# A change to a kernel

A Trainium2 kernel in Tile for eight cores. Each change is traced through the code before it is run; then its result is given, and at the end why.

## The inputs

From the reference program:

~~~python
kernel_name = 'mk_xattn_ffn_d1_seqx_r4_129f37'
~~~

The reference program's inputs, by name, type and shape, before any split over the cores:

~~~text
x: bfloat16 [4, 512, 512]
ctx_1024: bfloat16 [4, 512, 256]
L0_xattn_Wq: bfloat16 [128, 256]
L0_xattn_bq: bfloat16 [128]
L0_xattn_Wk: bfloat16 [128, 256]
L0_xattn_bk: bfloat16 [128]
L0_ffn_gate_cp: bfloat16 [8134]
L0_ffn_up_cp: bfloat16 [8134]
L0_ffn_down_cp: bfloat16 [8134]
~~~

## The kernel

This version passes the check below.

~~~python
import contextlib
import math
import ml_dtypes
import numpy as np
import concourse.bass as bass
from concourse import mybir
from concourse.kernels.custom_comms.operand import DstId, remote_transfer
from concourse.libnrt import (
    TRN2_NUM_CORES_PER_NODE,
    PhysicalAddress,
    get_dma_mask_from_physical,
    logical_to_physical_core_id,
)
BF = mybir.dt.bfloat16
F32 = mybir.dt.float32
U8 = mybir.dt.uint8
U32 = mybir.dt.uint32
I32 = mybir.dt.int32
ACT = mybir.ActivationFunctionType
ALU = mybir.AluOpType
AX = mybir.AxisListType
N_CTRL = 8134
N_FLAT = 1048576
INTER = 2048
HID = 512
SIZES = (3, 3, 3, 3, 3, 1)
NG = len(SIZES)
MW = 8
END_W = 2
MD = 20
CATMULL = ((0.0, -0.5, 1.0, -0.5), (1.0, 0.0, -2.5, 1.5), (0.0, 0.5, 2.0, -1.5), (0.0, 0.0, -0.5, 0.5))
def input_shard_spec():
    return {
        "x": (("core_a", "core_b"), "hbm", None),
        "ctx_1024": (("core_a", "core_b"), None, None),
    }
def _taylor(k, x):
    p = np.polynomial.polynomial.Polynomial(CATMULL[k])
    return np.stack([(p.deriv(d) if d else p)(x) / math.factorial(d) for d in range(4)], 0)
def _tables():
    bf = ml_dtypes.bfloat16
    t = np.linspace(0.0, N_CTRL - 1.0, N_FLAT, dtype=np.float64)
    tw = t.reshape(INTER, HID)
    cw = np.floor(tw[:, 0]).astype(np.int64)
    nw = np.floor(tw).astype(np.int64) - cw[:, None]
    dw = tw[:, 0] - cw
    perm = np.argsort(dw, kind="stable")
    L = np.zeros((HID, NG, 32))
    lsum = np.zeros((NG, 128))
    nodes_g, slots_g = [], []
    pos = 0
    for g, s in enumerate(SIZES):
        rows = perm[pos : pos + 128 * s]
        pos += 128 * s
        lo, hi = nw[rows].min(0), nw[rows].max(0)
        nodes, slots = [], []
        for q in range(4):
            h, used = 128 * q, 0
            while h < 128 * q + 128:
                e = h + 1
                while lo[h] == hi[h] and e < 128 * q + 128 and lo[e] == hi[e] == lo[h]:
                    e += 1
                m = e - h
                if m <= 4:
                    nd = np.arange(h, e)
                else:
                    c = (np.cos(np.pi * (np.arange(4)[::-1] + 0.5) / 4) / np.cos(np.pi / 8) + 1) / 2 * (m - 1)
                    nd = h + np.unique(np.round(c).astype(int))
                xs = np.arange(h, e, dtype=np.float64)
                for a in range(len(nd)):
                    v = np.ones(m)
                    for b in range(len(nd)):
                        if b != a:
                            v *= (xs - nd[b]) / (nd[a] - nd[b])
                    assert v.sum() > 0.2
                    L[h:e, g, used + a] = v / v.sum()
                    lsum[g, 32 * q + used + a] = v.sum()
                nodes += list(nd)
                slots += list(range(32 * q + used, 32 * q + used + len(nd)))
                used += len(nd)
                h = e
            assert used <= 32
        nodes_g.append(np.array(nodes))
        slots_g.append(np.array(slots))
    gw = np.zeros((8, MW, 3, 4, 2, 2, 128))
    maskw = np.zeros((8, 128, 256), np.uint8)
    tabs = np.zeros((8, 128, 4), np.uint32)
    tabc = np.zeros((8, 128, 32), np.float32)
    group_of = [g for g, s in enumerate(SIZES) for _ in range(s)]
    for r in range(8):
        for tl in range(2):
            tile = 2 * r + tl
            rows = perm[tile * 128 : tile * 128 + 128]
            nodes, slots = nodes_g[group_of[tile]], slots_g[group_of[tile]]
            center = dw[rows].mean()
            n = nw[rows][:, nodes]
            lo = n.min(0)
            assert (n.max(0) - lo).max() <= 1
            maskw[r, slots, tl * 128 : tl * 128 + 128] = (n - lo).T
            for side in range(2):
                seg = lo + side
                x = center + t[nodes] - seg
                for m in range(MW):
                    for k in range(4):
                        sel = seg + k == m
                        co = _taylor(k, x) * sel
                        for v, o in enumerate((0, -1, END_W)):
                            gw[r, min(max(m + o, 0), MW - 1), v, :, tl, side, slots] += (co * lsum[group_of[tile], slots]).T
            start = np.clip(cw[rows] - 1, 0, N_CTRL - MW)
            tabs[r, :, tl] = start
            sh = cw[rows] - 1 - start
            assert sh.min() >= -1
            assert set(sh[sh > 0]) <= {END_W}
            for d in range(4):
                for v, m in enumerate((sh == 0, sh == -1, sh > 0)):
                    tabc[r, :, 12 * tl + 4 * v + d] = m * (dw[rows] - center) ** d
    th = t.reshape(HID, INTER)
    cd = np.floor(th[:, 0]).astype(np.int64)
    dd = th[:, 0] - cd
    ti = t[:INTER][perm]
    lo = np.floor(ti).astype(np.int64)
    nd_ = np.floor(th).astype(np.int64)[:, perm] - cd[:, None] - lo[None]
    assert nd_.min() >= 0 and nd_.max() <= 1
    gd = np.zeros((MD, 4, 16, 2, 128))
    for side in range(2):
        seg = lo + side
        x = 0.5 + ti - seg
        for k in range(4):
            co = _taylor(k, x)
            for m in range(MD):
                gd[m, :, :, side, :] += (co * (seg + k == m)).reshape(4, 16, 128)
    maskd = np.zeros((8, 128, 16, 64), np.uint8)
    end_d = 0
    for r in range(8):
        hs = np.arange(64 * r, 64 * r + 64)
        maskd[r] = nd_[hs].reshape(64, 16, 128).transpose(2, 1, 0)
        start = np.clip(cd[hs] - 1, 0, N_CTRL - MD)
        tabs[r, :64, 2] = start
        sh = cd[hs] - 1 - start
        assert sh.min() >= -1
        for v, m in enumerate((sh == 0, sh == -1, sh > 0)):
            tabc[r, :64, 24 + v] = m
        if sh.max() > 0:
            end_d = int(sh.max())
            assert (sh > 0).sum() == 1
        for d in range(4):
            tabc[r, :64, 27 + d] = (dd[hs] - 0.5) ** d
    return dict(
        L=np.ascontiguousarray(L.reshape(4, 128, NG * 32).transpose(1, 0, 2)).astype(bf),
        gw=gw.reshape(8, MW * 12, 4, 128).astype(bf),
        maskw=maskw,
        tabs=np.ascontiguousarray(tabs.transpose(1, 0, 2)),
        tabc=tabc,
        gd=gd.reshape(MD * 4, 32, 128).astype(bf),
        maskd=maskd.reshape(8, 128, 1024),
        ident=np.eye(128).astype(bf),
        end_d=end_d,
        group_of=group_of,
    )
def _routes(node_id_4):
    phys = [logical_to_physical_core_id(lg, node_id_4, trn_type="TRN2") for lg in range(TRN2_NUM_CORES_PER_NODE)]
    res = {}
    for lg, ps in enumerate(phys):
        first = lg - lg % 8
        masks = [get_dma_mask_from_physical(p, phys[first]) for p in phys[first : first + 8]]
        res[ps] = (lg % 8, phys[first], masks[lg % 8], [sum(bin(m).count("1") for m in part) for part in (masks[1:4], masks[4:])])
    return res
def kernel(tc, ins, outs):
    nc = tc.nc
    T = _tables()
    cst = {k: nc.inline_tensor(T[k], name="tbl_" + k) for k in ("L", "gw", "maskw", "tabs", "tabc", "gd", "maskd", "ident")}
    vpid = nc.vector.partition_id()
    ET_ = mybir.EngineType
    with tc.sbuf_pool(name="sb", bufs=1) as sb, tc.psum_pool(name="ps", bufs=1) as ps:
        with tc.manual_schedule(engines={ET_.PE, ET_.DVE, ET_.Activation, ET_.Pool}), contextlib.ExitStack() as stack:
            _body(tc, ins, outs, T, cst, vpid, sb, ps, stack)
def _body(tc, ins, outs, T, cst, vpid, sb, ps, stack):
    nc = tc.nc
    group_of = T["group_of"]
    out = outs[0]
    n_arms = TRN2_NUM_CORES_PER_NODE * (1 if _routes(0) == _routes(1) else 4)
    eps = 1e-5
    ED = T["end_d"]
    def bank(b, dtype=F32):
        return ps.tile([128, 512 if dtype == F32 else 1024], dtype, name="bank" + b, tag="bank" + b)
    def one(ap):
        return ap.rearrange("a p f -> (a p) f")
    def sem_dep(dma, g):
        tc.add_manual_dep(dma.ins, g.ins.name, mybir.DependencyInfo(mybir.DependencyClass.Sync, mybir.DependencyReason.DATA), reason="pace")
    cmine = sb.tile([128, 2, 2, 128], BF, name="cmine")
    call = sb.tile([128, 8, 2, 2, 128], BF, name="call")
    dmine = sb.tile([128, 1024], BF, name="dmine")
    dall = sb.tile([128, 8, 16, 64], BF, name="dall")
    omine = sb.tile([128, 2, 512], BF, name="omine")
    oall = sb.tile([128, 8, 2, 512], BF, name="oall")
    tabs8 = sb.tile([128, 8, 4], U32, name="tabs8")
    nc.gpsimd.dma_start(out=tabs8[:], in_=cst["tabs"][:, :, :])
    cc = stack.enter_context(tc.collective(replica_groups=[list(range(8))], shared_outs=[call[:], dall[:], oall[:]], sems=8))
    ctx = sb.tile([128, 4, 256], BF, name="ctx")
    nc.sync.dma_start(out=ctx[:], in_=ins["ctx_1024"].rearrange("a (q p) c -> p (a q) c", p=128))
    ident = sb.tile([128, 128], BF, name="ident")
    nc.scalar.dma_start(out=ident[:], in_=cst["ident"][:, :])
    x = sb.tile([128, 2, 512], BF, name="x")
    xin = ins["x"].rearrange("a (t p) d -> p (a t) d", p=128)
    wqk = sb.tile([128, 2, 256], BF, name="wqk")
    bqk = sb.tile([128, 2], BF, name="bqk")
    nc.sync.dma_start(out=wqk[:, 1], in_=ins["L0_xattn_Wk"][:, :])
    nc.scalar.dma_start(out=wqk[:, 0], in_=ins["L0_xattn_Wq"][:, :])
    nc.sync.dma_start(out=x[:, 0], in_=xin[:, 0])
    nc.scalar.preload_act_table_set("natural_log_exp_and_others")
    nc.sync.dma_start(out=x[:, 1], in_=xin[:, 1])
    nc.sync.dma_start(out=bqk[:, 1:2], in_=ins["L0_xattn_bk"].rearrange("(p o) -> p o", o=1))
    nc.sync.dma_start(out=bqk[:, 0:1], in_=ins["L0_xattn_bq"].rearrange("(p o) -> p o", o=1))
    Lc = sb.tile([128, 4, NG * 32], BF, name="Lc")
    gd = sb.tile([80, 32, 128], BF, name="gd")
    def load_gd(q):
        return nc.sync.dma_start(out=gd[:, q * 8 : q * 8 + 8], in_=cst["gd"][:, q * 8 : q * 8 + 8, :])
    pid = nc.sync.partition_id()
    gw = sb.tile([MW * 12, 4, 128], BF, name="gw")
    nc.sync.dma_start(out=gw[:], in_=one(cst["gw"][bass.ds(pid, 1), :, :, :].rearrange("a p w r -> a p (w r)")).rearrange("p (w r) -> p w r", w=4))
    tabc = sb.tile([128, 32], F32, name="tabc")
    nc.sync.dma_start(out=tabc[:], in_=one(cst["tabc"][bass.ds(pid, 1), :, :]))
    nc.sync.dma_start(out=Lc[:], in_=cst["L"][:, :, :])
    maskw = sb.tile([128, 256], U8, name="maskw")
    nc.sync.dma_start(out=maskw[:], in_=one(cst["maskw"][bass.ds(pid, 1), :, :]))
    load_gd(0)
    warm = sb.tile([128, 512], BF, name="warm")
    nc.vector.memset(warm[:], 0.0)
    onesm = sb.tile([128, 1], BF, name="onesm")
    nc.vector.memset(onesm[:], 1.0 / HID)
    epst = sb.tile([128, 1], F32, name="epst")
    nc.vector.memset(epst[:], eps)
    mhalf = sb.tile([128, 2], F32, name="mhalf")
    nc.vector.memset(mhalf[:], -0.5)
    tab = sb.tile([128, 4], U32, name="tab")
    nc.vector.tensor_copy(tab[:], tabs8[:, bass.ds(vpid, 1), :].rearrange("p a k -> p (a k)"))
    rawW = sb.tile([128, 2, 2, MW], BF, name="rawW")
    rawD = sb.tile([64, 1 + MD + ED], BF, name="rawD")
    gs = []
    for tl in range(2):
        for w, nm in enumerate(("L0_ffn_gate_cp", "L0_ffn_up_cp")):
            gs.append(nc.gpsimd.indirect_dma_start(
                out=rawW[:, tl, w, :], out_offset=None,
                in_=ins[nm].rearrange("(n o) -> n o", o=1),
                in_offset=bass.IndirectOffsetOnAxis(ap=tab[:, tl : tl + 1], axis=0)))
    uW = sb.tile([128, 2, 2, MW * 12], BF, name="uW")
    uD = sb.tile([64, MD, 4], BF, name="uD")
    def w_coef(tl):
        nc.gpsimd.tensor_tensor(
            out=uW[:, tl].rearrange("p w (m k) -> p (w m) k", k=12),
            in0=rawW[:, tl].rearrange("p w m -> p (w m)").unsqueeze(2).to_broadcast([128, 2 * MW, 12]),
            in1=tabc[:, 12 * tl : 12 * tl + 12].unsqueeze(1).to_broadcast([128, 2 * MW, 12]), op=ALU.mult)
    gs.append(nc.gpsimd.indirect_dma_start(
        out=rawD[:, 1 : 1 + MD], out_offset=None,
        in_=ins["L0_ffn_down_cp"].rearrange("(n o) -> n o", o=1),
        in_offset=bass.IndirectOffsetOnAxis(ap=tab[:64, 2:3], axis=0)))
    w_coef(0)
    w_coef(1)
    sem_dep(load_gd(1), gs[1])
    maskd = sb.tile([128, 1024], U8, name="maskd")
    ld = nc.sync.dma_start(out=maskd[:], in_=one(cst["maskd"][bass.ds(pid, 1), :, :]))
    sem_dep(ld, gs[3])
    load_gd(2)
    load_gd(3)
    def fix(raw, n, e, sel, nm):
        p, a, b = raw.shape[:3]
        nc.gpsimd.tensor_copy(raw[:, :, :, 0:1], raw[:, :, :, 1:2])
        nc.gpsimd.tensor_copy(raw[:, :, :, 1 + n :], raw[:, :, :, n : n + 1].to_broadcast([p, a, b, e]))
        parts = []
        for v, o in enumerate((1, 0, 1 + e)):
            t = sb.tile([p, a, b, n], BF, name=f"fix{nm}{v}")
            nc.gpsimd.tensor_tensor(out=t[:], in0=raw[:, :, :, o : o + n], in1=sel(v).unsqueeze(2).unsqueeze(3).to_broadcast([p, a, b, n]), op=ALU.mult)
            parts.append(t)
        for t in parts[1:]:
            nc.gpsimd.tensor_tensor(out=parts[0][:], in0=parts[0][:], in1=t[:], op=ALU.add)
        return parts[0]
    wd = fix(rawD[:].unsqueeze(1).unsqueeze(1), MD, ED, lambda v: tabc[:64, 24 + v : 25 + v], "d")
    nc.gpsimd.tensor_tensor(
        out=uD[:], in0=wd[:, 0, 0, :].unsqueeze(2).to_broadcast([64, MD, 4]),
        in1=tabc[:64, 27:31].unsqueeze(1).to_broadcast([64, MD, 4]), op=ALU.mult)
    w_ps = bank("S")
    def spin(n, w_ps=w_ps):
        for _ in range(n):
            nc.tensor.matmul(w_ps[:], lhsT=warm[:, :128], rhs=warm[:], start=True, stop=True)
    spin(5)
    nc.tensor.matmul(w_ps[:, :320], lhsT=warm[:, :128], rhs=warm[:, :320], start=True, stop=True)
    cT = [sb.tile([128, 512], BF, name=f"cT{c}") for c in range(2)]
    wT = sb.tile([128, 512], BF, name="wT")
    mv1 = sb.tile([128, 2, 2], F32, name="mv1")
    rs1 = sb.tile([128, 2], F32, name="rs1")
    st1 = sb.tile([128, 2, 6], F32, name="st1")
    for c in range(2):
        cT_ps = bank(("Z0", "Z1")[c], BF)
        for q in range(4):
            nc.tensor.transpose(cT_ps[:, q * 128 : q * 128 + 128], ctx[:, q, c * 128 : c * 128 + 128], ident[:])
        (nc.vector.tensor_copy, nc.scalar.copy)[c](cT[c][:], cT_ps[:, :512])
    nc.vector.bn_stats(st1[:, 0], x[:, 0])
    wT_ps = bank("M", BF)
    for w in (1, 0):
        for c in range(2):
            nc.tensor.transpose(wT_ps[:, (w * 2 + c) * 128 : (w * 2 + c) * 128 + 128], wqk[:, w, c * 128 : c * 128 + 128], ident[:])
    spin(1)
    nc.vector.tensor_copy(wT[:], wT_ps[:, :512])
    nc.vector.bn_stats(st1[:, 1], x[:, 1])
    qk_ps = [bank("A0"), bank("A1"), bank("T"), bank("Z2")]
    for w, ps_, lo, hi in ((1, qk_ps[1], 0, 256), (1, qk_ps[3], 256, 512), (0, qk_ps[0], 0, 128), (0, qk_ps[2], 128, 512)):
        for c in range(2):
            nc.tensor.matmul(ps_[:, : hi - lo], lhsT=wT[:, (w * 2 + c) * 128 : (w * 2 + c) * 128 + 128], rhs=cT[c][:, lo:hi], start=c == 0, stop=c == 1)
    for t in range(2):
        nc.vector.bn_aggr(mv1[:, t], st1[:, t])
    qT = [sb.tile([128, 128], BF, name="qT0"), sb.tile([128, 384], BF, name="qT1")]
    kT = [sb.tile([128, 256], BF, name=f"kT{c}") for c in range(2)]
    tn = [sb.tile([128, 512], BF, name=f"tn{t}") for t in range(2)]
    def norm1(t):
        nc.vector.tensor_scalar(out=tn[t][:], in0=x[:, t], scalar1=mv1[:, t, 0:1], scalar2=rs1[:, t : t + 1], op0=ALU.subtract, op1=ALU.mult)
    nc.scalar.activation(kT[0][:], qk_ps[1][:, :256], ACT.Identity, bias=bqk[:, 1:2])
    nc.vector.tensor_scalar(out=kT[1][:], in0=qk_ps[3][:, :256], scalar1=bqk[:, 1:2], scalar2=None, op0=ALU.add)
    lnv = sb.tile([128, 2], F32, name="lnv")
    nc.scalar.activation(lnv[:], mv1[:, :, 1], ACT.Ln, bias=epst[:])
    nc.scalar.activation(rs1[:], lnv[:], ACT.Exp, scale=-0.5)
    nc.vector.tensor_scalar(out=qT[0][:], in0=qk_ps[0][:, :128], scalar1=bqk[:, 0:1], scalar2=None, op0=ALU.add)
    nc.scalar.activation(qT[1][:], qk_ps[2][:, :384], ACT.Identity, bias=bqk[:, 0:1])
    norm1(0)
    norm1(1)
    tT = sb.tile([128, 4, 256], BF, name="tT")
    xT = sb.tile([128, 4, 256], BF, name="xT")
    E = sb.tile([128, 4, 512], BF, name="E")
    ET = sb.tile([128, 4, 512], BF, name="ET")
    nmax = sb.tile([128, 4], F32, name="nmax")
    rsum = sb.tile([128, 4], F32, name="rsum")
    rinv = sb.tile([128, 4], F32, name="rinv")
    x2T = sb.tile([128, 4, 256], BF, name="x2T")
    sq = sb.tile([128, 4, 256], BF, name="sq")
    xps = {"t": None, "x": None}
    def xtrans(src, nm, bk):
        xps[nm] = bank(bk, BF)
        for q in range(4):
            for t in range(2):
                nc.tensor.transpose(xps[nm][:, q * 256 + t * 128 : q * 256 + t * 128 + 128], src(t)[:, q * 128 : q * 128 + 128], ident[:])
    def xevac(dst, nm, half, copy):
        hs = slice(half * 512, half * 512 + 512)
        copy(dst[:].rearrange("p q l -> p (q l)")[:, hs], xps[nm][:, hs])
    eb, tb, mb = {}, {}, {}
    def energy(q):
        eb[q] = bank(("A1", "A0", "S", "M")[q])
        for c in range(2):
            nc.tensor.matmul(eb[q][:, c * 256 : c * 256 + 256], lhsT=qT[0][:] if q == 0 else qT[1][:, q * 128 - 128 : q * 128], rhs=kT[c][:], start=c == 0, stop=c == 1, skip_group_check=True)
    def emax(q):
        nc.vector.tensor_reduce(out=nmax[:, q : q + 1], in_=eb[q][:], axis=AX.X, op=ALU.max, negate=True)
    def eexp(q):
        nc.scalar.activation(E[:, q], eb[q][:], ACT.Exp, bias=nmax[:, q : q + 1], accum_out=rsum[:, q : q + 1])
    def erec(a, b):
        nc.vector.reciprocal(rinv[:, a:b], rsum[:, a:b])
    def transp(q):
        tb[q] = bank(("T", "A1", "A0", "Z1")[q], BF)
        for j in range(4):
            nc.tensor.transpose(tb[q][:, j * 128 : j * 128 + 128], E[:, q, j * 128 : j * 128 + 128], ident[:])
    def tevac(q, copy=None):
        (copy or nc.scalar.copy)(ET[:, q, :], tb[q][:, :512])
    hs = [slice(0, 128), slice(128, 256)]
    def xmul(q, t):
        if t == 0:
            mb[q, t] = bank(("Z0", "T")[q % 2])[:, :128]
        else:
            if q == 0:
                mb["late"] = bank("Z0")
            mb[q, t] = mb["late"][:, q * 128 : q * 128 + 128]
        for j in range(4):
            nc.tensor.matmul(mb[q, t], lhsT=ET[:, q, j * 128 : j * 128 + 128], rhs=tT[:, j, hs[t]], start=j == 0 and (t == 0 or q == 0), stop=j == 3, skip_group_check=True)
    def xadd(q, t):
        nc.vector.scalar_tensor_tensor(out=x2T[:, q, hs[t]], in0=mb[q, t], scalar=rinv[:, q : q + 1], in1=xT[:, q, hs[t]], op0=ALU.mult, op1=ALU.add)
    def square(q, t, eng):
        eng.tensor_tensor(out=sq[:, q, hs[t]], in0=x2T[:, q, hs[t]], in1=x2T[:, q, hs[t]], op=ALU.mult)
    zb = {}
    def total(k, q, t):
        nc.tensor.matmul(zb[t, k][:, 384:385], lhsT=(sq if k else x2T)[:, q, hs[t]], rhs=onesm[:], start=False, stop=q == 3, skip_group_check=True)
    def zmul(q, t):
        if q % 2 == 0:
            zb[t, q // 2] = bank({(0, 0): "A1", (0, 1): "A0", (1, 0): "M", (1, 1): "S"}[t, q // 2])
        lo = (q % 2) * 192
        nc.tensor.matmul(zb[t, q // 2][:, lo : lo + 192], lhsT=x2T[:, q, hs[t]], rhs=Lc[:, q, :], start=q % 2 == 0, stop=q % 2 == 1, skip_group_check=True)
    uT = sb.tile([MW * 12, 2, 256], BF, name="uT")
    uDT = sb.tile([80, 64], BF, name="uDT")
    utb = []
    def w_trans(tl, bk):
        if tl == 0:
            utb.append(bank(bk, BF))
        for w in range(2):
            nc.tensor.transpose(utb[0][: MW * 12, tl * 256 + w * 128 : tl * 256 + w * 128 + 128], uW[:, tl, w], ident[:])
    def uTevac():
        nc.scalar.copy(uT[:].rearrange("p t i -> p (t i)"), utb[0][: MW * 12, :512])
    cps = []
    def w_mul(b0, b1):
        cps.extend([bank(b0), bank(b1)])
        for side in range(2):
            for tl in range(2):
                nc.tensor.matmul(cps[side][:, tl * 256 : tl * 256 + 256], lhsT=gw[:, tl * 2 + side, :], rhs=uT[:, tl], start=True, stop=True)
    def w_left():
        nc.scalar.copy(cmine[:].rearrange("p t w i -> p (t w i)"), cps[0][:])
    def w_sel():
        nc.vector.copy_predicated(cmine[:], maskw[:].rearrange("p (t i) -> p t i", t=2).unsqueeze(2).to_broadcast([128, 2, 2, 128]), cps[1][:].rearrange("p (t w i) -> p t w i", t=2, w=2))
        cc.remote_dma_broadcast_einops(call[:].rearrange("p r t w i -> p r (t w i)"), cmine[:].rearrange("p t w i -> p (t w i)"), remote_sem=cc.sems[0], repeat="R p f -> S p R f")
        cc.wait_inc(cc.sems[0], 16, acquire=[call[:]])
    uDT_ps = []
    def d_trans(bk):
        uDT_ps.append(bank(bk, BF))
        nc.tensor.transpose(uDT_ps[0][:80, :64], uD[:].rearrange("p m d -> p (m d)"), ident[:64, :64])
    def d_tevac():
        nc.vector.tensor_copy(uDT[:], uDT_ps[0][:80, :64])
    dps = {}
    def d_mul(half, side, bk):
        dps[half, side] = bank(bk)
        if True:
            for t8 in range(8):
                nc.tensor.matmul(dps[half, side][:, t8 * 64 : t8 * 64 + 64], lhsT=gd[:, (half * 8 + t8) * 2 + side, :], rhs=uDT[:], start=True, stop=True)
    def d_left(half):
        nc.scalar.copy(dmine[:, half * 512 : half * 512 + 512], dps[half, 0][:])
    def d_sel(half):
        sl = slice(half * 512, half * 512 + 512)
        nc.vector.copy_predicated(dmine[:, sl], maskd[:, sl], dps[half, 1][:])
        cc.remote_dma_broadcast_einops(dall[:, :, half * 8 : half * 8 + 8, :].rearrange("p r t h -> p r (t h)"), dmine[:, sl], remote_sem=cc.sems[1 + half], repeat="R p f -> S p R f")
        cc.wait_inc(cc.sems[1 + half], 16, acquire=[dall[:, :, half * 8 : half * 8 + 8, :]])
    vcp, scp = nc.vector.tensor_copy, nc.scalar.copy
    xtrans(lambda t: x[:, t], "x", "Z0")
    energy(0)
    emax(0)
    xevac(xT, "x", 0, scp)
    xevac(xT, "x", 1, scp)
    energy(1)
    energy(2)
    energy(3)
    xtrans(lambda t: tn[t], "t", "Z2")
    emax(1)
    eexp(0)
    emax(2)
    eexp(1)
    xevac(tT, "t", 0, vcp)
    transp(0)
    w_trans(0, "Z1")
    eexp(2)
    transp(1)
    w_trans(1, "Z1")
    tevac(0, vcp)
    xevac(tT, "t", 1, vcp)
    emax(3)
    uTevac()
    transp(2)
    tevac(1)
    tevac(2, vcp)
    nm = [sb.tile([128, 1], F32, name=f"nm{t}") for t in range(2)]
    msq = [sb.tile([128, 1], F32, name=f"msq{t}") for t in range(2)]
    var = [sb.tile([128, 1], F32, name=f"var{t}") for t in range(2)]
    rstd = [sb.tile([128, 1], F32, name=f"rstd{t}") for t in range(2)]
    diag = sb.tile([128, 2, 128], BF, name="diag")
    Zs = sb.tile([128, 2, NG, 4, 32], BF, name="Zs")
    Z = sb.tile([128, NG, 256], BF, name="Z")
    def moments(t):
        nc.scalar.activation(msq[t][:], zb[t, 0][:, 384:385], ACT.Square)
        nc.vector.tensor_scalar(out=nm[t][:], in0=zb[t, 0][:, 384:385], scalar1=-1.0, scalar2=None, op0=ALU.mult)
        nc.vector.scalar_tensor_tensor(out=var[t][:], in0=zb[t, 1][:, 384:385], scalar=eps, in1=msq[t][:], op0=ALU.add, op1=ALU.subtract)
        nc.gpsimd.tensor_tensor(out=rstd[t][:], in0=var[t][:], in1=mhalf[:, :1], op=ALU.pow)
    def znorm(t, c, act):
        src = zb[t, c][:, :384].rearrange("p (q g j) -> p q g j", q=2, g=NG)
        dst = Zs[:, t, :, 2 * c : 2 * c + 2, :].rearrange("p g q j -> p q g j")
        if act:
            nc.scalar.activation(dst, src, ACT.Identity, bias=nm[t][:])
        else:
            nc.vector.tensor_scalar(out=dst, in0=src, scalar1=nm[t][:], scalar2=None, op0=ALU.add)
    def zscale(t):
        nc.vector.tensor_scalar(out=diag[:, t], in0=ident[:], scalar1=rstd[t][:], scalar2=None, op0=ALU.mult)
    zt = {}
    gc = (slice(0, 2), slice(2, 6))
    def ztrans(t, c, bk):
        zt[t, c] = bank(bk)
        for k, g in enumerate(range(NG)[gc[c]]):
            nc.tensor.matmul(zt[t, c][:, k * 128 : k * 128 + 128], lhsT=Zs[:, t, g].rearrange("p q j -> p (q j)"), rhs=diag[:, t], start=k == 0, stop=True, skip_group_check=True)
    def zevac(t, c, copy):
        n = len(range(NG)[gc[c]])
        copy(Z[:, gc[c], hs[t]], zt[t, c][:, : n * 128].rearrange("p (g l) -> p g l", g=n))
    acc = {}
    accb = {}
    def residual(half, bk):
        accb[half] = bank(bk)
        for t in range(2):
            acc[t, half * 256] = accb[half][:, t * 256 : t * 256 + 256]
            for q in range(2):
                nc.tensor.matmul(acc[t, half * 256][:, q * 128 : q * 128 + 128], lhsT=x2T[:, half * 2 + q, hs[t]], rhs=ident[:], start=t == 0 and q == 0, stop=False, skip_group_check=True)
    xmul(0, 0)
    eexp(3)
    w_mul("S", "Z2")
    erec(0, 3)
    xadd(0, 0)
    square(0, 0, nc.gpsimd)
    xmul(1, 0)
    d_trans("A0")
    w_left()
    xadd(1, 0)
    square(1, 0, nc.gpsimd)
    w_sel()
    transp(3)
    tevac(3)
    xmul(2, 0)
    zmul(0, 0)
    zmul(1, 0)
    nc.scalar.preload_act_table_set("silu_and_others")
    xadd(2, 0)
    erec(3, 4)
    square(2, 0, nc.vector)
    d_tevac()
    xmul(3, 0)
    zmul(2, 0)
    for q in range(3):
        total(0, q, 0)
    for q in range(2):
        total(1, q, 0)
    xadd(3, 0)
    square(3, 0, nc.vector)
    xmul(0, 1)
    xmul(1, 1)
    total(0, 3, 0)
    zmul(3, 0)
    total(1, 2, 0)
    total(1, 3, 0)
    moments(0)
    znorm(0, 0, True)
    znorm(0, 1, True)
    xmul(2, 1)
    xmul(3, 1)
    d_mul(0, 0, "Z1")
    d_mul(0, 1, "Z2")
    d_left(0)
    xadd(0, 1)
    square(0, 1, nc.gpsimd)
    xadd(1, 1)
    square(1, 1, nc.gpsimd)
    xadd(2, 1)
    zscale(0)
    xadd(3, 1)
    d_mul(1, 0, "T")
    zmul(0, 1)
    zmul(1, 1)
    ztrans(0, 0, "A1")
    zevac(0, 0, scp)
    ztrans(0, 1, "A0")
    zevac(0, 1, scp)
    d_sel(0)
    residual(0, "Z0")
    zmul(2, 1)
    zmul(3, 1)
    for q in range(4):
        total(0, q, 1)
    square(2, 1, nc.vector)
    square(3, 1, nc.vector)
    d_left(1)
    cuts = ((0, 256), (256, 512))
    def finish(t2, lo, hi, sem):
        nc.scalar.copy(omine[:, t2, lo:hi], acc[t2, lo][:, : hi - lo])
        dst = out.rearrange("b (hh t p) d -> t p (b hh) d", hh=2, t=2)[t2][:, :, lo:hi]
        for arm in tc.SwitchCoreId([mybir.EngineType.Pool, mybir.EngineType.SP], n=n_arms):
            rank, to, mask, arrivals = _routes(arm.node_id_4 & 1)[arm.pa.phys]
            if rank:
                pa = PhysicalAddress.from_phys(to)
                cc.remote_dma_fused([remote_transfer(
                    dst_ids=[DstId(rid=pa.rid, pnc=pa.pnc)], dma_engine_mask=mask, remote_sem=cc.sems[sem[rank > 3]].sem,
                    src=omine[:, t2, lo:hi], dst=oall[:, rank, t2, lo:hi])])
            else:
                nc.sync.dma_start(out=dst[:, 0], in_=omine[:, t2, lo:hi])
                if sem[0] == sem[1]:
                    parts = ((1, 8, sum(arrivals)),)
                else:
                    parts = ((1, 4, arrivals[0]), (4, 8, arrivals[1]))
                for a, b, n in parts:
                    cc.wait_inc(cc.sems[sem[a > 1]], n, acquire=[oall[:, a:b, t2, lo:hi]])
                    nc.sync.dma_start(out=dst[:, a:b], in_=oall[:, a:b, t2, lo:hi])
    it = {}
    pairs = [("Z1", "Z2"), ("A0", "T"), ("Z1", "M"), ("A0", "Z2"), ("Z1", "M"), ("S", "A1"), ("A0", "Z2"), ("Z1", "M")]
    gus = {}
    def gate_up(t2, s, comb=True):
        gu = gus[t2, s] = [bank(b) for b in pairs[t2 * 4 + s]]
        for w in range(2):
            for t4 in range(4):
                t = s * 4 + t4
                nc.tensor.matmul(gu[w][:, t4 * 128 : t4 * 128 + 128], lhsT=call[:, t // 2, t % 2, w, :], rhs=Z[:, group_of[t], hs[t2]], start=True, stop=True)
        if comb:
            combine(t2, s)
    def combine(t2, s):
        gu = gus[t2, s]
        sl = sb.tile([128, 512], BF, name="silu", bufs=3)
        it[t2, s] = sb.tile([128, 512], BF, name=f"inter{t2}{s}")
        nc.scalar.activation(sl[:], gu[0][:], ACT.Silu)
        nc.vector.tensor_tensor(out=it[t2, s][:], in0=gu[1][:], in1=sl[:], op=ALU.mult)
    def down(t2, s, lo, hi):
        for t in range(s * 4, s * 4 + 4):
            nc.tensor.matmul(acc[t2, lo][:, : hi - lo], lhsT=it[t2, s][:, (t % 4) * 128 : (t % 4) * 128 + 128], rhs=dall[:, lo // 64 : hi // 64, t, :], start=False, stop=t == 15, skip_group_check=True)
    gate_up(0, 0, False)
    for q in range(4):
        total(1, q, 1)
    d_mul(1, 1, "A1")
    moments(1)
    znorm(1, 0, False)
    d_sel(1)
    combine(0, 0)
    zscale(1)
    gate_up(0, 1, False)
    znorm(1, 1, True)
    combine(0, 1)
    gate_up(0, 2)
    ztrans(1, 0, "S")
    zevac(1, 0, scp)
    ztrans(1, 1, "A1")
    zevac(1, 1, scp)
    gate_up(0, 3)
    residual(1, "T")
    gate_up(1, 0)
    gate_up(1, 1)
    down(0, 0, 0, 256)
    down(0, 1, 0, 256)
    down(0, 0, 256, 512)
    down(0, 1, 256, 512)
    gate_up(1, 2)
    gate_up(1, 3)
    down(0, 2, 0, 256)
    down(0, 3, 0, 256)
    finish(0, 0, 256, (3, 3))
    down(0, 2, 256, 512)
    down(0, 3, 256, 512)
    finish(0, 256, 512, (4, 4))
    for i, (lo, hi) in enumerate(cuts):
        for k in range(4):
            down(1, k, lo, hi)
        finish(1, lo, hi, ((5, 5), (6, 7))[i])
~~~

## The check

Each version is built for the chip and then run in the instruction-level simulator with its race detector on. The run must end, and the outputs must be finite and agree with the reference within bounds. A version can fail by a data race, a semaphore race, a deadlock, NaN or inf, wrong values, a read of memory that it has not written, or a refusal by the build. The simulator fills memory that was never written with NaN and refuses most reads of bytes that still belong to an earlier tile. Tile gives a tile its slot at its first write; tiles of one tag take their slots in the order in which the code first writes them, while other ready work may be reordered; a deadlock over slots is found when the kernel is built.

## Change 1, to the kernel above

~~~diff
--- before.py
+++ after.py
@@ -496,6 +496,74 @@
     w_left()
     xadd(1, 0)
     square(1, 0, nc.gpsimd)
+    d_tevac()
+    w_sel()
+    transp(3)
+    tevac(3)
+    xmul(2, 0)
+    zmul(0, 0)
+    zmul(1, 0)
+    d_mul(0, 0, "S")
+    nc.scalar.preload_act_table_set("silu_and_others")
+    xadd(2, 0)
+    erec(3, 4)
+    square(2, 0, nc.vector)
+    xmul(3, 0)
+    xmul(0, 1)
+    zmul(2, 0)
+    for q in range(3):
+        total(0, q, 0)
+    for q in range(2):
+        total(1, q, 0)
+    xadd(3, 0)
+    square(3, 0, nc.vector)
+    total(0, 3, 0)
+    zmul(3, 0)
+    total(1, 2, 0)
+    total(1, 3, 0)
+    moments(0)
+    d_left(0)
+    for q in range(1, 4):
+        xmul(q, 1)
+    d_mul(0, 1, "Z2")
+    d_mul(1, 0, "T")
+    def znorm(t, c, act):
+        src = zb[t, c][:, :384].rearrange("p (q g j) -> p q g j", q=2, g=NG)
+        dst = Zs[:, t, :, 2 * c : 2 * c + 2, :].rearrange("p g q j -> p q g j")
+        if act:
+            nc.scalar.activation(dst, src, ACT.Identity, bias=nm[t][:])
+        else:
+            nc.vector.tensor_scalar(out=dst, in0=src, scalar1=nm[t][:], scalar2=None, op0=ALU.add)
+    def zscale(t):
+        nc.vector.tensor_scalar(out=diag[:, t], in0=ident[:], scalar1=rstd[t][:], scalar2=None, op0=ALU.mult)
+    zt = {}
+    gc = (slice(0, 2), slice(2, 6))
+    def ztrans(t, c, bk):
+        zt[t, c] = bank(bk)
+        for k, g in enumerate(range(NG)[gc[c]]):
+            nc.tensor.matmul(zt[t, c][:, k * 128 : k * 128 + 128], lhsT=Zs[:, t, g].rearrange("p q j -> p (q j)"), rhs=diag[:, t], start=k == 0, stop=True, skip_group_check=True)
+    def zevac(t, c, copy):
+        n = len(range(NG)[gc[c]])
+        copy(Z[:, gc[c], hs[t]], zt[t, c][:, : n * 128].rearrange("p (g l) -> p g l", g=n))
+    acc = {}
+    accb = {}
+    def residual(half, bk):
+        accb[half] = bank(bk)
+        for t in range(2):
+            acc[t, half * 256] = accb[half][:, t * 256 : t * 256 + 256]
+            for q in range(2):
+                nc.tensor.matmul(acc[t, half * 256][:, q * 128 : q * 128 + 128], lhsT=x2T[:, half * 2 + q, hs[t]], rhs=ident[:], start=t == 0 and q == 0, stop=False, skip_group_check=True)
+    xmul(0, 0)
+    eexp(3)
+    w_mul("S", "Z2")
+    erec(0, 3)
+    xadd(0, 0)
+    square(0, 0, nc.gpsimd)
+    xmul(1, 0)
+    d_trans("A0")
+    w_left()
+    xadd(1, 0)
+    square(1, 0, nc.gpsimd)
     w_sel()
     transp(3)
     tevac(3)
@@ -552,6 +620,21 @@
     square(2, 1, nc.vector)
     square(3, 1, nc.vector)
     d_left(1)
+    znorm(0, 0, True)
+    znorm(0, 1, False)
+    zscale(0)
+    d_sel(0)
+    ztrans(0, 0, "A1")
+    zevac(0, 0, scp)
+    ztrans(0, 1, "A0")
+    zevac(0, 1, scp)
+    for q in range(4):
+        xadd(q, 1)
+        square(q, 1, nc.gpsimd)
+    zmul(0, 1)
+    zmul(1, 1)
+    d_mul(1, 1, "A1")
+    d_left(1)
     cuts = ((0, 256), (256, 512))
     def finish(t2, lo, hi, sem):
         nc.scalar.copy(omine[:, t2, lo:hi], acc[t2, lo][:, : hi - lo])
@@ -573,7 +656,7 @@
                     cc.wait_inc(cc.sems[sem[a > 1]], n, acquire=[oall[:, a:b, t2, lo:hi]])
                     nc.sync.dma_start(out=dst[:, a:b], in_=oall[:, a:b, t2, lo:hi])
     it = {}
-    pairs = [("Z1", "Z2"), ("A0", "T"), ("Z1", "M"), ("A0", "Z2"), ("Z1", "M"), ("S", "A1"), ("A0", "Z2"), ("Z1", "M")]
+    pairs = [("Z1", "Z2"), ("A0", "T"), ("Z1", "A1"), ("A0", "Z2"), ("Z1", "A1"), ("A0", "Z2"), ("S", "M"), ("Z1", "A1")]
     gus = {}
     def gate_up(t2, s, comb=True):
         gu = gus[t2, s] = [bank(b) for b in pairs[t2 * 4 + s]]
@@ -593,38 +676,42 @@
         for t in range(s * 4, s * 4 + 4):
             nc.tensor.matmul(acc[t2, lo][:, : hi - lo], lhsT=it[t2, s][:, (t % 4) * 128 : (t % 4) * 128 + 128], rhs=dall[:, lo // 64 : hi // 64, t, :], start=False, stop=t == 15, skip_group_check=True)
     gate_up(0, 0, False)
+    d_sel(1)
+    combine(0, 0)
+    gate_up(0, 1)
+    zmul(2, 1)
+    zmul(3, 1)
+    for q in range(4):
+        total(0, q, 1)
+    gate_up(0, 2, False)
     for q in range(4):
         total(1, q, 1)
-    d_mul(1, 1, "A1")
+    residual(0, "Z0")
     moments(1)
-    znorm(1, 0, False)
-    d_sel(1)
-    combine(0, 0)
+    combine(0, 2)
+    gate_up(0, 3)
     zscale(1)
-    gate_up(0, 1, False)
+    znorm(1, 0, True)
     znorm(1, 1, True)
-    combine(0, 1)
-    gate_up(0, 2)
+    residual(1, "T")
+    down(0, 0, 0, 256)
+    down(0, 1, 0, 256)
     ztrans(1, 0, "S")
     zevac(1, 0, scp)
-    ztrans(1, 1, "A1")
+    ztrans(1, 1, "M")
     zevac(1, 1, scp)
-    gate_up(0, 3)
-    residual(1, "T")
+    down(0, 0, 256, 512)
+    down(0, 1, 256, 512)
     gate_up(1, 0)
     gate_up(1, 1)
-    down(0, 0, 0, 256)
-    down(0, 1, 0, 256)
-    down(0, 0, 256, 512)
-    down(0, 1, 256, 512)
-    gate_up(1, 2)
-    gate_up(1, 3)
     down(0, 2, 0, 256)
     down(0, 3, 0, 256)
     finish(0, 0, 256, (3, 3))
     down(0, 2, 256, 512)
     down(0, 3, 256, 512)
     finish(0, 256, 512, (4, 4))
+    gate_up(1, 2)
+    gate_up(1, 3)
     for i, (lo, hi) in enumerate(cuts):
         for k in range(4):
             down(1, k, lo, hi)
~~~

### Trace

1. Inventory of the diff, in order.
 - Hunk 1, after the first `square(1, 0, nc.gpsimd)`: adds `d_tevac()`, `w_sel()`, `transp(3)`, `xmul`, `zmul`, `d_mul(0, 0, "S")`, `total`, `moments(0)`, `d_left(0)`, `xmul(q, 1)`, `d_mul(0, 1, "Z2")` and `d_mul(1, 0, "T")`. It then adds a second copy of the helper definitions, and a second copy of the run from `xmul(0, 0)` to `square(1, 0, nc.gpsimd)`, after which the old text continues with `w_sel()`. Tags touched: S, Z2, T, Z0, Z1, A0, A1, M. Semaphore touched: `cc.sems[0]`.
 - Hunk 2, after `d_left(1)`: adds a second `znorm(0, *)`, `zscale(0)`, `d_sel(0)`, `ztrans`, `zevac`, `xadd(q, 1)`, `zmul(0, 1)`, `zmul(1, 1)`, `d_mul(1, 1, "A1")` and `d_left(1)`.
 - Hunk 3: new `pairs` for `gate_up`.
 - Hunk 4: the tail is reordered; `total`, `residual(0, "Z0")`, `zmul(2, 1)`, `down` and `ztrans(1, 1, "M")` move or repeat.

2. Names in the inserted half of hunk 1. `zb`, `mb`, `cps`, `dps`, `uDT_ps` and `moments` are all defined above it. The second `def znorm` ... `def residual` rebind the same bodies, and `zt`, `acc`, `accb` start empty again with nothing stored in them before. No name error arises.

3. First trip through the inserted run, PE order by bank. `w_mul("S", "Z2")` has run once, so `cps = [S#w, Z2#w]`. `d_trans("A0")` gave `uDT_ps = [A0#u]`, and `d_tevac()` reads `uDT_ps[0]`, which is written. `w_left()` read S#w and `w_sel()` reads Z2#w. `transp(3)` takes Z1 after `uTevac()` has read `utb[0]`. `zmul(0, 0)` takes A1 after `tevac(1)`. `d_mul(0, 0, "S")` makes a new tile S#d. Its write needs slot S, so it needs every accessor of S#w to be done. Within this trip those are the four `w_mul` matmuls and `w_left()`, all earlier. Taken alone, this trip is consistent.

4. Rest of that trip. `zmul(2, 0)` takes A0 as A0#z, after the last use of A0#u seen so far (`d_tevac()`). `xmul(0, 1)` takes Z0 after `xadd(2, 0)`, which stands before it. `d_mul(0, 1, "Z2")` makes Z2#d after `w_sel()` has read Z2#w. `d_mul(1, 0, "T")` follows `xadd(3, 0)`. These hold as long as nothing later returns to an older tile.

5. Does the second copy return to older tiles? `xmul(0, 0)` does `mb[q, t] = bank(...)`, a fresh Z0 tile. The never-read `mb["late"]` has only finished writers, so it can be released. `eexp(3)` reads `eb[3]`, the M tile. No M tile has been made since `energy(3)`, because the first `zmul(0, 1)` stands further down, so this read is still of the holder. Its Exp comes after `preload_act_table_set("silu_and_others")`; the ScalarE page of the Trainium skill says that a load is normally put before an activation that needs one, so nothing certain fails here.

6. Second `w_mul("S", "Z2")`. The line is `cps.extend([bank(b0), bank(b1)])`, so the list becomes `[S#w, Z2#w, S#x, Z2#x]`. The loop then writes `cps[side][:, tl * 256 : tl * 256 + 256]` with side 0 and 1. Trips: side 0, tl 0 writes S#w columns 0 to 255; side 0, tl 1 writes S#w 256 to 511; side 1, tl 0 writes Z2#w 0 to 255; side 1, tl 1 writes Z2#w 256 to 511. The new tiles S#x and Z2#x are never touched. The list was built for a single call.

7. What follows for slot S? `bank` uses one tag per bank, and the pool is opened with `bufs=1`, so S has one slot. S#w now has accessors after S#d: these matmuls, and the second `w_left()`, which reads `cps[0][:]`. S#d gets its slot at its first write, the first matmul of `d_mul(0, 0, "S")`. That matmul must wait for the release of S#w, and the release waits for all accessors of S#w, including the second `w_mul` matmuls. Those stand behind `d_mul(0, 0, "S")` on PE, and `manual_schedule` lists `ET_.PE`, so PE keeps its written order. The cycle is: the S#d matmul waits for S#w's release, which waits for a later PE matmul, which waits behind the S#d matmul. No schedule breaks it.

8. Is this the only such pair? `d_mul(0, 1, "Z2")` needs Z2#w released, while side 1 of the second `w_mul` writes Z2#w later on PE, which is the same cycle. The second `d_trans("A0")` appends to `uDT_ps` but transposes into `uDT_ps[0]`, namely A0#u, after `zmul(2, 0)` has claimed A0#z. That is a third cycle on PE.

9. Hunk 2. `znorm(0, 0, True)` reads `zb[0, 0]`, an A1 tile, after `ztrans(0, 0, "A1")` in the older text has claimed A1. The Activation order is: `zevac(0, 0, scp)` reads the new A1 tile, and the repeated `znorm` comes later. The new tile's first write waits for that `znorm`, which sits behind `zevac` on Activation, which waits for the new tile. This is another closed loop, across two engines.

10. Semaphores and tail. `w_sel()` now sends twice on `cc.sems[0]` with `wait_inc(..., 16)` each time, rewriting `cmine` and `call`. That may expose a semaphore or data race, but only if a built kernel exists. In hunk 4, `residual(0, "Z0")` also runs twice, with values depending on flags already set. Both concern a run that step 7 places out of reach. Shapes and engines of the added operations are the helpers' own, so no operand rule is broken.

11. Weighing. The slot cycle on S in step 7 is certain on every schedule and is found while the kernel is built, ahead of any race or wrong value in the simulator. A builder that instead objected to use of a superseded tile would be a refusal, but the stated slot rule gives a deadlock. The forecast is a deadlock over PSUM slots at build, met first at `d_mul(0, 0, "S")` against the second `w_mul`.

Verdict before the run: it deadlocks (chance of passing: 2 in 100).

### Result

The version deadlocked.

~~~text
concourse.bass_interp.DeadlockException: Deadlock detected!
Tile bankS_381 (needed by I-382, InstMatmult from kernel.py::415) is waiting for a slot of tag 'bankS' (without tag= or offset=, a tile's tag is its name) of pool 'ps' (bufs=1); all of that tag's slots are held by bankS_344.
If the tiles on a line above must be live at the same time, raise bufs= for their tag or give some of them another tag.
Core 0, ins I-383, InstMatmult from kernel.py::415 deadlocked waiting for instruction I-382, InstMatmult from kernel.py::415 to start in instruction I-383
Core 0, ins I-384, InstMatmult from kernel.py::415 deadlocked waiting for instruction I-383, InstMatmult from kernel.py::415 to start in instruction I-384
Core 0, ins I-386, InstMatmult from kernel.py::415 deadlocked waiting for instruction I-384, InstMatmult from kernels/tile_own_3
~~~

## Trying a fix

Step 7 found this: `bankS_381`, needed by I-382, is S#d; `bankS_344`, the holder, is S#w; I-383 and I-384 queue behind I-382. The message is cut. The superseded old run must go, from the second `xmul(0, 0)` to the first `d_left(1)`, curing steps 8 and 9 too.

~~~diff
--- before.py
+++ after.py
@@ -554,71 +554,4 @@
             for q in range(2):
                 nc.tensor.matmul(acc[t, half * 256][:, q * 128 : q * 128 + 128], lhsT=x2T[:, half * 2 + q, hs[t]], rhs=ident[:], start=t == 0 and q == 0, stop=False, skip_group_check=True)
-    xmul(0, 0)
-    eexp(3)
-    w_mul("S", "Z2")
-    erec(0, 3)
-    xadd(0, 0)
-    square(0, 0, nc.gpsimd)
-    xmul(1, 0)
-    d_trans("A0")
-    w_left()
-    xadd(1, 0)
-    square(1, 0, nc.gpsimd)
-    w_sel()
-    transp(3)
-    tevac(3)
-    xmul(2, 0)
-    zmul(0, 0)
-    zmul(1, 0)
-    nc.scalar.preload_act_table_set("silu_and_others")
-    xadd(2, 0)
-    erec(3, 4)
-    square(2, 0, nc.vector)
-    d_tevac()
-    xmul(3, 0)
-    zmul(2, 0)
-    for q in range(3):
-        total(0, q, 0)
-    for q in range(2):
-        total(1, q, 0)
-    xadd(3, 0)
-    square(3, 0, nc.vector)
-    xmul(0, 1)
-    xmul(1, 1)
-    total(0, 3, 0)
-    zmul(3, 0)
-    total(1, 2, 0)
-    total(1, 3, 0)
-    moments(0)
-    znorm(0, 0, True)
-    znorm(0, 1, True)
-    xmul(2, 1)
-    xmul(3, 1)
-    d_mul(0, 0, "Z1")
-    d_mul(0, 1, "Z2")
-    d_left(0)
-    xadd(0, 1)
-    square(0, 1, nc.gpsimd)
-    xadd(1, 1)
-    square(1, 1, nc.gpsimd)
-    xadd(2, 1)
-    zscale(0)
-    xadd(3, 1)
-    d_mul(1, 0, "T")
-    zmul(0, 1)
-    zmul(1, 1)
-    ztrans(0, 0, "A1")
-    zevac(0, 0, scp)
-    ztrans(0, 1, "A0")
-    zevac(0, 1, scp)
-    d_sel(0)
-    residual(0, "Z0")
-    zmul(2, 1)
-    zmul(3, 1)
-    for q in range(4):
-        total(0, q, 1)
-    square(2, 1, nc.vector)
-    square(3, 1, nc.vector)
-    d_left(1)
     znorm(0, 0, True)
     znorm(0, 1, False)
~~~

Each bank tile now has all its uses written before its successor's first write: `w_left()` ends S#w before `d_mul(0, 0, "S")`, and `w_sel()` ends Z2#w before `d_mul(0, 1, "Z2")`. Every stage and each send runs once. The repeated definitions rebind equal bodies and empty dictionaries. The remaining risk is a use in the moved tail that the cycle hid; following each bank through `pairs` shows none, so a pass is expected. Chance of passing: 92 in 100.

The patched version passed the check.

The run confirms that with the superseded run gone the build ends and the check passes; the patched version was not run on a chip. The patch cures the fault for the check and keeps the new order. It gives up only the old run's repeated work and leaves the harmless second definitions. Indexing the newest tiles in `w_mul`, and in `w_left` and `w_sel` as well, would mend the S and Z2 cycles alone. In `w_mul` only it would not: the second `w_left()` would still read `cps[0]`, behind a `d_left(0)` that waits for S#d on Activation. The cycles on Z2, A0 and A1 were not tested alone.

## Why change 1 failed

The deciding rule is Tile's slot rule, which the message shows at work: a first write waits until the tag's slot is released, and a release waits for every accessor. With `bufs=1`, an accessor written later on the same in-order engine can never come first. In the original kernel `w_mul` was safe because it was called once, so `cps[0]` and `cps[1]` were its newest tiles.

On a chip. The build stops while the instructions are being ordered, so no program exists and nothing reaches a chip.

The trace in hindsight. The forecast was right. Steps 6 and 7 decided it: `cps` holds four tiles, the loop touches the first two, and the cycle on S is the one that the message names.

Step 3 miscounts: of the four `w_mul` matmuls only the two of side 0 write S#w, and the other two write Z2#w. The cycle does not depend on the count.

Step 10 is false where it says the second `residual(0, "Z0")` has "values depending on flags already set". Its first matmul has `start=t == 0 and q == 0`, which clears the bank's bits on a fresh tile.

The message settles only the S cycle. The further cycles in steps 8 and 9, on Z2, A0 and A1, follow from the code but were not run alone. The patched version has none: `w_mul` and `d_trans` are called once, and `znorm(0, 0, True)` precedes `ztrans(0, 0, "A1")`. The doubled `w_sel()` send is gone too; what it would have done was never run.

To carry over. When a pasted block makes a helper run twice, check whether it appends new tiles to a list but indexes the old ones. If so, look for a tile of the same tag written between the two calls, since with `bufs=1` that tile's first write waits for the old tile's later uses. Where one of those uses stands behind that write on an in-order engine, or depends on it, no order exists.
